# A change to a kernel

A Trainium2 kernel in raw Bass for eight cores. Each change is traced through the code before it is run; then its result is given, and at the end why.

## The inputs

From the reference program:

~~~python
kernel_name = 'mk_sandwich_d1_jaxref_2048_b9476f'
def setup_inputs(seed: int = 0):
    np.random.seed(seed)
    _w = jnp.asarray
    def _L0_attn_setup():
        import jax, jax.numpy as jnp
        import numpy as np
        EMBED_DIM = 2048
        NUM_Q_HEADS = 16
        NUM_KV_HEADS = 4
        HEAD_DIM = EMBED_DIM // NUM_Q_HEADS
        MAX_POS = 4096
        BASE_THETA = 10000.0
        def _precompute_rope(head_dim, base_theta, context_length):
            k = np.arange(0, head_dim, 2)[:head_dim // 2].astype(np.float32)
            inv_freq = 1.0 / base_theta ** (k / head_dim)
            positions = np.arange(context_length, dtype=np.float32)
            angles = positions[:, None] * inv_freq[None, :]
            angles = np.concatenate([angles, angles], axis=-1)
            return (jnp.asarray(np.cos(angles)), jnp.asarray(np.sin(angles)))
        def _apply_rope(x, cos, sin):
            S = x.shape[2]
            H = x.shape[3]
            x1 = x[..., :H // 2]
            x2 = x[..., H // 2:]
            c = cos[:S][None, None, :, :]
            s = sin[:S][None, None, :, :]
            rotated = jnp.concatenate([-x2, x1], axis=-1)
            return (x * c + rotated * s).astype(x.dtype)
        key = jax.random.key(seed)
        kx, kq, kk, kv, ko = jax.random.split(key, 5)
        B, S, D = (2, 2048, EMBED_DIM)
        kv_dim = HEAD_DIM * NUM_KV_HEADS
        std = 0.02
        return {'x': jax.random.normal(kx, (B, S, D), dtype=jnp.float32), 'Wq': jax.random.normal(kq, (D, D), dtype=jnp.float32) * std, 'Wk': jax.random.normal(kk, (kv_dim, D), dtype=jnp.float32) * std, 'Wv': jax.random.normal(kv, (kv_dim, D), dtype=jnp.float32) * std, 'Wo': jax.random.normal(ko, (D, D), dtype=jnp.float32) * std}
    _L0_attn_in = _L0_attn_setup()
    def _L0_ffn_setup():
        import jax, jax.numpy as jnp
        import numpy as np
        EPS = 1e-08
        def _quantize(w):
            gamma = jnp.mean(jnp.abs(w))
            return jnp.clip(jnp.round(w / (gamma + EPS)), -1.0, 1.0)
        def _bitlinear(x, w):
            return jnp.matmul(x, _quantize(w).T)
        key = jax.random.key(seed)
        k1, k2, k3, k4 = jax.random.split(key, 4)
        d, h = (2048, 5632)
        x = jax.random.normal(k1, (4, 2048, d), dtype=jnp.float32)
        w1 = jax.random.normal(k2, (h, d), dtype=jnp.float32)
        w2 = jax.random.normal(k3, (h, d), dtype=jnp.float32)
        w3 = jax.random.normal(k4, (d, h), dtype=jnp.float32)
        return {'x': x, 'w1': w1, 'w2': w2, 'w3': w3}
    _L0_ffn_in = _L0_ffn_setup()
    _d = {
        "L0_attn_x": _L0_attn_in["x"],
        "L0_attn_Wq": _L0_attn_in["Wq"],
        "L0_attn_Wk": _L0_attn_in["Wk"],
        "L0_attn_Wv": _L0_attn_in["Wv"],
        "L0_attn_Wo": _L0_attn_in["Wo"],
        "L0_ffn_w1": _L0_ffn_in["w1"],
        "L0_ffn_w2": _L0_ffn_in["w2"],
        "L0_ffn_w3": _L0_ffn_in["w3"],
    }
    _x0 = _d["L0_attn_x"]
    _d["L0_attn_x"] = jax.random.normal(jax.random.fold_in(jax.random.key(seed), 1), (16, 2048, 2048), dtype=_x0.dtype)
    del _x0
    return _d
~~~

## The kernel

This version passes the check below. Parts that the changes do not touch are left out, as marked.

~~~python
import math
from contextlib import ExitStack
import numpy as np
import ml_dtypes
import concourse.bass as bass
import concourse.mybir as mybir
from concourse.bass_utils import run_bass_kernel_spmd
F32 = mybir.dt.float32
BF16 = mybir.dt.bfloat16
F16 = mybir.dt.float16
F8 = mybir.dt.float8e4
AF = mybir.ActivationFunctionType
ALU = mybir.AluOpType
AX = mybir.AxisListType
N_CORES = 8
P = 128
NB, S, D, HD, NQ, NKV, HF = 2, 2048, 2048, 128, 16, 4, 5632
KV = NKV * HD
GRP = NQ // NKV
TT = S // P
DC = D // P
NT = NB * TT
NST = 4
HP = HF // P // 2
HH = HF // 2
NU3 = 4 * HP
SCALE = 1.0 / math.sqrt(HD)
CSHIFT = 30.0
EPS = 1e-5
QEPS = 1e-8
KB = 1024
STEPS = [(h, qg) for h in range(NQ) for qg in range(4)]
NSTEP = len(STEPS)
PAIRS = []
FIRST = []
for _s, (_h, _qg) in enumerate(STEPS):
    FIRST.append(len(PAIRS))
    PAIRS += [(_s, "off", 2 * _j) for _j in range(2 * _qg)]
    PAIRS += [(_s, "da", 4 * _qg), (_s, "db", 4 * _qg + 2)]
NPAIR = len(PAIRS)
FIRST.append(NPAIR)
PAIR_COLS = {"off": 1024, "da": 896, "db": 384}
ATT_RING = 6
PRODS = [(1, 0), (6, 1), (7, 2), (5, 3), (2, 0), (4, 2), (3, 3)]
LHS = {1: 4, 2: 5, 3: 3, 4: 6, 5: 2, 6: 0, 7: 1}
RHS = {1: 4, 2: 5, 3: 6, 4: 3, 5: 0, 6: 1, 7: 2}
NU = 2 * HP
NGU = 2 * NU
NG = NGU // 2
G_AT = [[i for i in range(NG) if i * 60 // NG == st] for st in range(NSTEP)]
G_UP_TO = [sum(len(x) for x in G_AT[:st + 1]) for st in range(NSTEP)]
THR_AT = {31: 0, 61: 1}
EARLY_AT = {(62, 2): (TT, 0), (62, 4): (TT, 1), (63, 1): (TT + 1, 0), (63, 4): (TT + 1, 1)}
P_LATE = 12
Q_FIRST = [(mat, p, half) for p in range(P_LATE) for mat in range(2) for half in range(2)]
Q_LATE = [(mat, p, half) for p in range(P_LATE, HP) for mat in range(2) for half in range(2)]
QD_UNITS = Q_FIRST[1::3]
QA_UNITS = [u for i, u in enumerate(Q_FIRST) if i % 3 != 1]
assert len(QD_UNITS) == NQ and len(QA_UNITS) == 2 * NQ
SIGNS_AFTER = [(0, 1), (1, 2), (1, 3), (1, 4)]
Q_INNER = [{}, {2: 2, 3: 5}, {3: 3, 4: 3, 5: 3}, {3: 2, 4: 2, 5: 2, 6: 2, 7: 2}]
class Sem:
    def __init__(self, nc, stack, name, step=1):
        self.h = stack.enter_context(nc.semaphore(name))
        self.step = step
    def up(self):
        return self.h, self.step
    def ge(self, k):
        assert k > 0
        return self.h, k * self.step
class Mem:
    def __init__(self, nc, stack, ins, out):
        self.ins, self.out = ins, out
        self.ps = stack.enter_context(nc.psum_tensor("PS", [P, 4096], F32))
        self.lo = 20480
        self.hi = nc.SBUF_PARTITION_SIZE_BYTES - 32
        self.arena = nc.alloc_sbuf_tensor_at("ARENA", [P, self.hi - self.lo], mybir.dt.uint8, offset=self.lo)
        def dt(name, shape, dtype):
            return nc.dram_tensor(name, shape, dtype, kind="Internal").ap()
        self.wo_h = dt("wo_h", [DC, P, D], BF16)
        self.oT_h = dt("oT_h", [NB, NQ, P, S], BF16)
        self.y_h = dt("y_h", [NT * P, D], F32)
        self.xT_h = dt("xT_h", [NST, 2, 2, P, 8, 512], F16)
        self.wv_h = dt("wv_h", [2, HP, 2, P, 7 * 512], F8)
        self.w3v_h = dt("w3v_h", [2, 7, P, HP, 512], F8)
        self.hv_h = dt("hv_h", [NST, 7, 4, P, HP, P], F16)
        self.f_h = dt("f_h", [NT * P, 1024], F32)
        self.thr_h = dt("thr_h", [4, 1], F32)
        o = 0
        self.ident = self.sb(o, [P, P], BF16)
        self.ident16 = self.sb(o + 256, [P, P], F16)
        self.mask = self.sb(o + 512, [P, P], BF16)
        o = 768
        self.c_eps = self.sb(o, [P, 1], F32)
        self.c_eps16 = self.sb(o + 4, [P, 1], F32)
        self.c_ncs = self.sb(o + 8, [P, 1], F32)
        self.c_zero = self.sb(o + 12, [P, 1], F32)
        self.thr = self.sb(o + 16, [P, 4], F32)
        self.nthr = self.sb(o + 32, [P, 4], F32)
        self.gs = self.sb(o + 48, [P, 4], F32)
        self.gsum = self.sb(o + 64, [1, 8], F32)
        self.rec = [self.sb(o + 96 + 16 * i, [P, 4], F32) for i in range(2)]
        self.bn = [self.sb(o + 128 + 96 * i, [P, 4, 6], F32) for i in range(4)]
        self.mv = [self.sb(o + 512 + 8 * i, [P, 2], F32) for i in range(4)]
        self.lnv = [self.sb(o + 544 + 4 * i, [P, 1], F32) for i in range(4)]
        self.rstd = [self.sb(o + 560 + 4 * i, [P, 1], F32) for i in range(4)]
        self.nmr = [self.sb(o + 576 + 4 * i, [P, 1], F32) for i in range(2)]
        o = 1536
        self.gpart = self.sb(o, [P, NGU], F32)
        self.gpart3 = self.sb(o + 4 * NGU, [P, NU3], F32)
        o = 2304
        self.cos = self.sb(o, [P, S], F16)
        self.ssin = self.sb(o + 4 * KB, [P, S], F16)
        a0 = o + 8 * KB
        self.ln1T = self.sb(a0, [P, DC, S], F16)
        o = a0 + 64 * KB
        self.kT = self.sb(o, [P, NKV, S], BF16)
        self.vaug = self.sb(o + 16 * KB, [P, NKV, TT, HD + 1], BF16)
        o += 16 * KB + 16512
        self.qT = [self.sb(o + 4 * KB * i, [P, S], BF16) for i in range(2)]
        self.wq = [self.sb(o + 8 * KB + 4 * KB * i, [P, DC, P], BF16) for i in range(2)]
        self.att = [self.sb(o + 16 * KB + 2 * KB * i, [P, 1024], BF16) for i in range(ATT_RING)]
        self.onrm = [self.sb(o + 28 * KB + KB * i, [P, 4, P], BF16) for i in range(2)]
        self.oTs = [self.sb(o + 30 * KB + KB * i, [P, 512], BF16) for i in range(2)]
        self.rtmp = self.sb(o + 32 * KB, [P, 512], BF16)
        o += 33 * KB
        bg = o
        self.wk = self.sb(bg, [P, NKV, DC, HD], BF16)
        self.wv = self.sb(bg + 16 * KB, [P, DC, KV], BF16)
        self.sga = [self.sb(bg + 8 * KB * i, [P, 2048], F16) for i in range(2)]
        self.sgc = [self.sb(bg + 4 * KB + 8 * KB * i, [P, 2048], F16) for i in range(2)]
        self.var = [self.sb(bg + 16 * KB + 8 * KB * i, [P, 8, 512], F16) for i in range(2)]
        o += 32 * KB
        xo = o
        self.xa = [self.sb(xo + i, [P, D], F32) for i in (0, 8 * KB, 24 * KB)]
        self.rawd = [self.sb(xo + 16 * KB, [P, 2048], F32), self.xa[2]]
        self.ln1 = [self.sb(xo + 16 * KB + 4 * KB * i, [P, D], F16) for i in range(2)]
        self.wo = self.sb(a0, [P, DC, D], BF16)
        o = a0 + 64 * KB
        self.oTl = [self.sb(o + 8 * KB * i, [P, NQ, 256], BF16) for i in range(2)]
        self.yp = self.sb(o + 16 * KB, [P, D], F32)
        self.ys = [self.sb(o + 24 * KB + 8 * KB * i, [P, D], F32) for i in range(2)]
        self.xst = [self.sb(x, [P, DC, 256], F16) for x in (o + 48 * KB + 256, o + 40 * KB)]
        self.oTl0 = self.sb(o + 24 * KB + 16512, [P, NQ, 256], BF16)
        o3 = a0 + 120 * KB + 512
        o4 = a0 + 160 * KB + 512
        assert o4 <= xo
        at0 = [o3, o3 + 8 * KB, o3 + 16 * KB, a0, o3 + 24 * KB, o3 + 32 * KB, a0 + 8 * KB]
        at1 = [a0 + 80 * KB + 8 * KB * i for i in range(5)] + [o4, o4 + 8 * KB]
        self.xv = [[self.sb(x, [P, 8, 512], F16) for x in at] for at in (at0, at1)]
        self.wr = [self.sb(x, [P, 2, 7, 4, P], F8) for x in (xo + 24 * KB, a0 + 64 * KB, a0 + 72 * KB)]
        self.varu = self.sb(a0 + 16 * KB, [P, 8, 512], F16)
        o = a0 + 24 * KB
        self.p1 = self.sb(o, [P, 512], F32)
        self.p7 = self.sb(o + 2 * KB, [P, 512], F32)
        self.u = self.sb(o + 4 * KB, [P, 512], F32)
        self.w = self.sb(o + 6 * KB, [P, 512], F32)
        self.hst = self.sb(o + 8 * KB, [P, 8, 4, 2, P], F16)
        self.c1 = self.sb(o + 24 * KB, [P, 3, 512], F32)
        self.c2 = self.sb(o + 30 * KB, [P, 3, 512], F32)
        self.sig = self.sb(o + 36 * KB, [P, 512], F32)
        self.ru = [self.sb(o4 + 8 * KB * i, [P, 2048], F32) for i in range(2)]
        o = o4 + 16 * KB
        self.raw3 = [self.sb(o + 4 * KB * i, [P, 1024], F32) for i in range(2)]
        o = 2304
        self.sgu = [self.sb(o + 4 * KB * i, [P, 2048], F16) for i in range(2)]
        self.sg3a = self.sb(o, [P, 1024], F16)
        self.sg3c = self.sb(o + 2 * KB, [P, 1024], F16)
        self.var3 = self.sb(o + 4 * KB, [P, 8, 256], F16)
        d0 = 2304
        wat = {4: d0, 1: d0 + 11 * KB, 2: o3, 0: o3 + 11 * KB, 5: o3 + 22 * KB,
               3: d0 + 24 * KB, 6: d0 + 35 * KB}
        self.w3 = [self.sb(wat[i], [P, HP, 512], F8) for i in range(7)]
        hs = 5632
        hat = [o3 + 33 * KB, o4 + 16 * KB, xo + 24 * KB]
        o = d0 + 46 * KB
        hat += [o + hs * i for i in range(8)]
        o += hs * 8
        self.hr = [self.sb(x, [P, HP, P], F16) for x in hat]
        self.fb = [self.sb(o + 8 * KB * i, [P, 2, 1024], F32) for i in range(2)]
        self.gb = [self.sb(o + 16 * KB + 4 * KB * i, [P, 1024], F32) for i in range(2)]
# ... lines 182 to 200 left out
    def f(self, bank, width=512):
        return self.ps[:, bank * 512:bank * 512 + width]
    def h(self, bank, dtype, width):
        return self.ps[:].bitcast(dtype)[:, bank * 1024:bank * 1024 + width]
class Sems:
    def __init__(self, nc, stack):
        def one(name, step=1):
            return Sem(nc, stack, name, step)
# ... lines 209 to 290 left out
def kv_index(b, tq, g):
    return (b * 4 + tq) * 4 + g
def rope_done_k(b, tq, g):
    return 4 * (b * 80 + tq * 4 + g + 1)
def rope_done_q(b, h, qg):
    return 4 * (b * 80 + 16 + h * 4 + qg + 1)
def q_index(b, h, qg):
    return b * 64 + h * 4 + qg
NQU = NST * HP
NHR = 11
def kv_order(b, tq):
    if b == 0 and tq == 0:
        return [("K", g) for g in range(NKV)] + [("V", g) for g in range(NKV)]
    return [(k, g) for g in range(NKV) for k in ("K", "V")]
UV_SLOT = {4: 0, 2: 1, 6: 2, 5: 3, 0: 4, 1: 5, 3: 6}
def late_job(q, slot):
    if 1 <= q <= 4:
        return 3 * (q - 1) + slot
    i = 12 + 2 * (q - 5) + slot // 2
    return i if slot != 1 and q >= 5 and i < len(Q_LATE) else None
def gamma_job(q, slot):
    i = 3 * (q - 19) + slot
    return i if 0 <= i < NU3 else None
def quant_job(q, slot):
    i = 3 * (q - 52) + slot
    return i if 0 <= i < NU3 else None
THR3_AT = 49
W3_AT = NQU - 6
def d_token(i):
    return (i // 4) * 1024 + (i % 4) * P
def sync_program(e, m, s):
    ins = m.ins
    def x_tile(t):
        if t >= 3:
            e.wait_ge(*s.l1n.ge(t - 2))
        b, i = divmod(t, TT)
        if t == TT:
            e.wait_ge(*s.ga.ge(NG))
            e.wait_ge(*s.gd.ge(NG))
        e.dma_start(m.xa[t % 3][:], ins["x"][b, i * P:(i + 1) * P, :]).then_inc(*s.ld_xa[t % 3].up())
# ... lines 331 to 336 left out
    for b in range(NB):
        for st, (h, qg) in enumerate(STEPS):
            n = b * NSTEP + st
            if b == 0 and st == NSTEP - 4:
                for t in range(TT, TT + 3):
                    x_tile(t)
            e.wait_ge(*s.oc.ge(n + 1))
            e.dma_start(m.oT_h[b, h, :, qg * 512:(qg + 1) * 512], m.oTs[n % 2][:]).then_inc(*s.st_o[n % 2].up())
            if b == 0 and st >= NSTEP - 3:
                x_tile(TT + 3 + st - (NSTEP - 3))
            if b == 1 and st == NSTEP - 5:
                e.wait_ge(*s.qp.ge(2 * 64))
                e.wait_ge(*s.st_o[0].ge(NSTEP // 2))
                e.wait_ge(*s.st_o[1].ge(NSTEP // 2))
                e.dma_start(m.oTl0[:], m.oT_h[0, :, :, 0:256].rearrange("h p t -> p h t")).then_inc(*s.ld_o0.up())
                e.wait_ge(*s.wo_c.ge(DC))
# ... lines 353 to 359 left out
    def o_load(k):
        b, i = divmod(k, 8)
        if k >= 3:
            e.wait_ge(*s.wop.ge(4 * 2 * (k - 1)))
        e.dma_start(m.oTl[k % 2][:], m.oT_h[b, :, :, i * 256:(i + 1) * 256].rearrange("h p t -> p h t")
                    ).then_inc(*s.ld_o[k % 2].up())
    def xr_load(g):
        b, i = divmod(g, TT)
        if g >= 2:
            e.wait_ge(*s.yv.ge(4 * (g - 1)))
        e.dma_start(m.xa[g % 2][:], ins["x"][b, i * P:(i + 1) * P, :]).then_inc(*s.ld_xr[g % 2].up())
    def y_keep(g):
        e.wait_ge(*s.ya.ge(g + 1))
        e.dma_start(m.y_h[g * P:(g + 1) * P, :], m.ys[g % 2][:]).then_inc(*s.st_y[g % 2].up())
    def x_store(g):
        st, th, c0 = g // 8, g % 8 // 4, (g - 1) % 4 * P
        k = g // 2
        e.wait_ge(*s.ev3.ge(2 * (g + 1)))
        for kh in range(2):
            e.dma_start(m.xT_h[st, kh, th, :, :, c0:c0 + 256], m.xst[k % 2][:, 8 * kh:8 * kh + 8, :]
                        ).then_inc(*s.st_x[k % 2].up())
    e.wait_ge(*s.sqa.ge(2 * NQ))
    xr_load(0)
    xr_load(1)
    e.wait_ge(*s.av.ge(2 * NPAIR))
    o_load(1)
    o_load(2)
    e.wait_ge(*s.st_o[0].ge(NSTEP))
    e.wait_ge(*s.st_o[1].ge(NSTEP))
    for g in range(NT):
        if g % 2 == 0 and g >= 4 and g // 2 + 1 < NT // 2:
# ... lines 391 to 411 left out
        st, p = divmod(q, HP)
# ... lines 413 to 458 left out
def xv_load(e, m, s, st, k):
    for i in range(2):
        e.wait_ge(*s.st_x[i].ge(4 * (st + 1)))
    if st >= 2:
        e.wait_ge(*s.up.ge(14 * HP * (st - 1)))
    xv = m.xv[st % 2]
    at, kh, th = ((4, 0, 0), (2, 0, 1), (6, 1, 1))[k]
    e.dma_start(xv[UV_SLOT[at]][:], m.xT_h[st, kh, th]).then_inc(*s.ld_xv[st % 2].up())
def x21_load(e, m, s, st):
    e.dma_start(m.xv[st % 2][UV_SLOT[5]][:], m.xT_h[st, 1, 0]).then_inc(*s.ld_x21[st % 2].up())
def w_load(e, m, s, k):
    q, mat = divmod(k, 2)
    if k >= 3:
        e.wait_ge(*s.up.ge(7 * (k - 2)))
    if P_LATE <= q < HP:
        e.wait_ge(*s.st_vu.ge(4 * (q - P_LATE) + 2 * mat + 2))
    for half in range(2):
        e.dma_start(m.wr[k % 3][:, half].rearrange("p a b c -> p (a b c)"), m.wv_h[mat, q % HP, half]
                    ).then_inc(*s.ld_w[k % 3].up())
def h_store(e, m, s, q):
    st, p = divmod(q, HP)
    e.wait_ge(*s.uv.ge(16 * (q + 1)))
    for a in range(7):
        e.dma_start(m.hv_h[st, a, :, :, p - 1:p + 1, :].rearrange("i p k t -> p i (k t)"),
                    m.hst[:, a].rearrange("p i k t -> p i (k t)")).then_inc(*s.st_h.up())
def h_load(e, m, s, k):
    r, k7 = divmod(k, 7)
    i = r % 16
    if k >= NHR:
        e.wait_ge(*s.dn.ge(k - NHR + 1))
    e.dma_start(m.hr[k % NHR][:], m.hv_h[i // 4, LHS[PRODS[k7][0]], i % 4]).then_inc(*s.ld_h[k % NHR].up())
def f_store(e, m, s, r):
    t0 = d_token(r)
    e.wait_ge(*s.da.ge(3 * r + 3))
    e.wait_ge(*s.dv.ge(5 * r + 5))
    e.dma_start(m.f_h[t0:t0 + P, :], m.fb[r % 2][:, 0, :]).then_inc(*s.st_f[r % 2].up())
    e.dma_start(m.f_h[t0 + 512:t0 + 512 + P, :], m.fb[r % 2][:, 1, :]).then_inc(*s.st_f[r % 2].up())
def y_store(e, m, s, r):
    t0 = d_token(r - 16)
    for half in range(2):
        b, t = divmod(t0 + 512 * half, S)
        e.wait_ge(*s.fo.ge(2 * (r - 16) + half + 1))
        e.dma_start(m.out[b, t:t + P, :], m.yl[half][:].rearrange("p a b -> p (a b)")
                    ).then_inc(*s.st_out[half].up())
def gpsimd_program(e, m, s):
    ins = m.ins
    def wq_load(i):
        if i >= 2:
            e.wait_ge(*s.qp.ge(4 * (i - 1)))
        e.dma_start(m.wq[i % 2].rearrange("p a b -> p (a b)"), ins["wq"][i % NQ]).then_inc(*s.ld_wq[i % 2].up())
    def unit(u):
        mat, r = divmod(u, NU)
        return (mat,) + divmod(r, 2)
    def a_load(i):
        mat, p, half = unit(2 * i) if i < NG else QA_UNITS[i - NG]
        if 2 <= i < NG + 2:
            e.wait_ge(*s.ga.ge(i - 1))
        elif i >= NG + 2:
            e.wait_ge(*s.sqa.ge(i - 1 - NG))
        e.dma_start(m.xa[i % 2][:], ins["w12"][mat, p, half]).then_inc(*s.ld_ra[i % 2].up())
    def d_load(i):
        mat, p, half = unit(2 * i + 1) if i < NG else QD_UNITS[i - NG]
        if 2 <= i < NG + 2:
            e.wait_ge(*s.gd.ge(i - 1))
        elif i >= NG + 2:
            e.wait_ge(*s.vqd.ge(7 * (i - 2 - NG) + 2))
        e.dma_start(m.rawd[i % 2][:], ins["w12"][mat, p, half]).then_inc(*s.ld_rd[i % 2].up())
    def v_store(var, u, landed):
        mat, p, half = u
        e.dma_start(m.wv_h[mat, p, half], var[:, 0:7, :].rearrange("p a b -> p (a b)")).then_inc(*landed.up())
# ... lines 529 to 551 left out
    for st, (h, qg) in enumerate(STEPS):
        if qg == 0:
            wq_load(h + 2)
        while n < G_UP_TO[min(st + 1, NSTEP - 1)]:
            a_load(n)
            d_load(n)
# ... lines 558 to 560 left out
        if st in THR_AT:
# ... lines 562 to 581 left out
    def ru_load(i):
        mat, p, half = Q_LATE[i]
        if i >= 2:
            e.wait_ge(*s.squ.ge(i - 1))
        e.dma_start(m.ru[i % 2][:], ins["w12"][mat, p, half]).then_inc(*s.ld_ru[i % 2].up())
    def r3_load(i):
        if i >= 2:
            if i - 2 < NU3:
                e.wait_ge(*s.g3a.ge(i - 1))
            else:
                e.wait_ge(*s.s3.ge(i - 1 - NU3))
        e.dma_start(m.raw3[i % 2][:], ins["w3"][i % NU3]).then_inc(*s.ld_r3[i % 2].up())
    def v3_store(i):
        j, k, sub = i // (2 * HP), i // 2 % HP, i % 2
        e.wait_ge(*s.q3.ge(4 * (i + 1)))
        e.dma_start(m.w3v_h[j, :, :, k, sub * 256:(sub + 1) * 256].rearrange("a p c -> p a c"),
                    m.var3[:, 0:7, :]).then_inc(*s.st_v3.up())
# ... lines 599 to 616 left out
    def f_and_y(r):
        for half in range(2):
            tok = d_token(r - 16) + 512 * half
            e.dma_start(m.gb[half][:], m.f_h[tok:tok + P, :]).then_inc(*s.ld_g[half].up())
        for half in range(2):
            tok = d_token(r - 16) + 512 * half
            if r > 16:
                e.wait_ge(*s.st_out[half].ge(r - 16))
            e.dma_start(m.yl[half][:].rearrange("p a b -> p (a b)"), m.y_h[tok:tok + P, :]
                        ).then_inc(*s.ld_y[half].up())
# ... lines 627 to 637 left out
def tensor_program(e, m, s):
    def transposes(ln, bank, half, done):
        for k in range(8):
            dc = 8 * half + k
            mm = e.transpose(m.h(bank, F16, 1024)[:, k * P:(k + 1) * P], ln[:, dc * P:(dc + 1) * P], m.ident16[:])
        mm.then_inc(*done.up())
    def transposes1(t):
        e.wait_ge(*s.l1n.ge(t + 1))
        if t == TT + 2:
            e.wait_ge(*s.oc.ge(NSTEP))
        if t >= 1:
            e.wait_ge(*s.ev1.ge(2 * t))
        for half in range(2):
            transposes(m.ln1[t % 2], 6 + half, half, s.tp1)
    def transposes_early(t, half):
        if half == 0:
            e.wait_ge(*s.l1n.ge(t + 1))
        if t == TT and half == 0:
            e.wait_ge(*s.rope.ge(rope_done_q(0, NQ - 1, 3)))
        else:
            e.wait_ge(*s.ev1.ge(2 * t + half))
        transposes(m.ln1[t % 2], 6, half, s.tp1)
    def transposes3(g):
        e.wait_ge(*s.l3v.ge(3 * (g + 1)))
        if g >= 1:
            e.wait_ge(*s.ev3.ge(2 * g))
        else:
            e.wait_ge(*s.oc.ge(2 * NSTEP))
        for half in range(2):
            transposes(m.ln1[g % 2], 6 + half, half, s.tp3)
    def kv(b):
        t0 = b * TT
        if b == 0:
            e.wait_ge(*s.ld_c.ge(3))
        else:
            e.wait_ge(*s.ex.ge(NPAIR))
        for t in range(t0 + 2 * b, t0 + 4):
            transposes1(t)
        before = []
        for tq in range(4):
            e.wait_ge(*s.ev1.ge(2 * (t0 + 4 * tq + 4)))
            for kind, g in kv_order(b, tq):
                j = len(before)
                if j >= 4:
                    k0, q0, g0 = before[j - 4]
                    if k0 == "K":
                        e.wait_ge(*s.rope.ge(rope_done_k(b, q0, g0)))
                    else:
                        e.wait_ge(*s.vcp.ge(16 * b + 4 * q0 + g0 + 1))
                if tq == 0:
                    if kind == "K":
                        e.wait_ge(*s.ld_wk[g].ge(1))
                    else:
                        e.wait_ge(*s.ld_wv.ge(1))
                if kind == "K":
                    for dc in range(DC):
                        mm = e.matmul(m.f(j % 4), m.wk[:, g, dc, :], m.ln1T[:, dc, tq * 512:(tq + 1) * 512],
                                      start=dc == 0, stop=dc == DC - 1)
                    mm.then_inc(*s.kp.up())
                else:
                    t = 4 * tq + g
                    for dc in range(DC):
                        mm = e.matmul(m.f(j % 4), m.ln1T[:, dc, t * P:(t + 1) * P], m.wv[:, dc, :],
                                      start=dc == 0, stop=dc == DC - 1)
                    mm.then_inc(*s.vp.up())
                    if tq < 3:
                        transposes1(t0 + t + 4)
                before.append((kind, tq, g))
    def q_proj(b, h, qg, d0, d1):
        i = b * NQ + h
        bank = 7 if h == 0 and qg % 2 else 6
        if d0 == 0:
            if qg == 0:
                e.wait_ge(*s.ld_wq[i % 2].ge(i // 2 + 1))
            if h == 0:
                if qg < 2:
                    e.wait_ge(*s.ev1.ge(2 * TT * (b + 1)))
                else:
                    e.wait_ge(*s.rope.ge(rope_done_q(b, 0, qg - 2)))
            elif h == 1 and qg == 0:
                e.wait_ge(*s.rope.ge(rope_done_q(b, 0, 2)))
            elif qg:
                e.wait_ge(*s.rope.ge(rope_done_q(b, h, qg - 1)))
            else:
                e.wait_ge(*s.rope.ge(rope_done_q(b, h - 1, 3)))
        for dc in range(d0, d1):
            mm = e.matmul(m.f(bank), m.wq[i % 2][:, dc, :], m.ln1T[:, dc, qg * 512:(qg + 1) * 512],
                          start=dc == 0, stop=dc == DC - 1)
        if d1 == DC:
            mm.then_inc(*s.qp.up())
    def scores(b, n):
        st, kind, kt = PAIRS[n]
        h, qg = STEPS[st]
        if n == 0:
            e.wait_ge(*s.rope.ge(rope_done_k(b, 3, 3)))
            e.wait_ge(*s.vcp.ge(TT * (b + 1)))
        if n == FIRST[st]:
            e.wait_ge(*s.rope.ge(rope_done_q(b, h, qg)))
        if n >= 2:
            e.wait_ge(*s.ex.ge(b * NPAIR + n - 1))
        kT = m.kT[:, h // GRP]
        q = m.qT[h % 2][:, qg * 512:(qg + 1) * 512]
        bank = 2 * (n % 2)
        if kind == "off":
            e.matmul(m.f(bank), kT[:, kt * P:(kt + 1) * P], q, start=True, stop=True)
            mm = e.matmul(m.f(bank + 1), kT[:, kt * P + P:kt * P + 2 * P], q, start=True, stop=True)
        elif kind == "da":
            e.matmul(m.f(bank), kT[:, kt * P:(kt + 1) * P], q, start=True, stop=False, skip_group_check=True)
            e.matmul(m.f(bank + 1, 384), kT[:, kt * P + P:kt * P + 2 * P], q[:, P:512], start=True, stop=False,
                     skip_group_check=True)
            e.matmul(m.f(bank, P), m.ident[:], m.mask[:], start=False, stop=True, skip_group_check=True)
            mm = e.matmul(m.f(bank + 1, P), m.ident[:], m.mask[:], start=False, stop=True, skip_group_check=True)
        else:
            ps = m.f(bank)
            e.matmul(ps[:, 0:256], kT[:, kt * P:(kt + 1) * P], q[:, 256:512], start=True, stop=False,
                     skip_group_check=True)
            e.matmul(ps[:, 256:384], kT[:, kt * P + P:kt * P + 2 * P], q[:, 384:512], start=False, stop=False,
                     skip_group_check=True)
            e.matmul(ps[:, 0:P], m.ident[:], m.mask[:], start=False, stop=False, skip_group_check=True)
            mm = e.matmul(ps[:, 256:384], m.ident[:], m.mask[:], start=False, stop=True, skip_group_check=True)
        mm.then_inc(*s.sc.up())
    def avs(b, n):
        st, kind, kt = PAIRS[n]
        h, qg = STEPS[st]
        e.wait_ge(*s.ex.ge(b * NPAIR + n + 1))
        if n == FIRST[st] and b * NSTEP + st:
            e.wait_ge(*s.nv.ge(2 * (b * NSTEP + st)))
        att = m.att[(b * NPAIR + n) % ATT_RING]
        at = 0
        for k in range(2):
            q0 = {"off": 0, "da": k, "db": 2 + k}[kind]
            for qt in range(q0, 4):
                bank, c = 4 + qt // 2, qt % 2 * (HD + 1)
                mm = e.matmul(m.f(bank)[:, c:c + HD + 1], att[:, at:at + P], m.vaug[:, h // GRP, kt + k, :],
                              start=kt + k == 0 and qt % 2 == 0, stop=kt + k == 4 * qg + qt, skip_group_check=True)
                at += P
        mm.then_inc(*s.av.up())
    def o_transposes(b, st):
        n = b * NSTEP + st
        e.wait_ge(*s.nv.ge(2 * (n + 1)))
        if st == 0:
            e.wait_ge(*s.rope.ge(rope_done_q(b, 0, 3)))
        if n:
            e.wait_ge(*s.oc.ge(n))
        for qt in range(4):
            mm = e.transpose(m.h(7, BF16, 512)[:, qt * P:(qt + 1) * P], m.onrm[n % 2][:, qt, :], m.ident[:])
        mm.then_inc(*s.ot.up())
    def attention(b):
        for qg in range(4):
            q_proj(b, 0, qg, 0, DC)
        scores(b, 0)
        scores(b, 1)
        for n in range(NPAIR + 1):
            if n >= 1:
                avs(b, n - 1)
            if n + 2 < NPAIR:
                scores(b, n + 2)
            if n == NPAIR:
                break
            st = PAIRS[n][0]
            h, qg = STEPS[st]
            k = n - FIRST[st]
            if k == 0 and st:
                h0, qg0 = STEPS[st - 1]
                if h0 + 1 < NQ:
                    q_proj(b, h0 + 1, qg0, sum(Q_INNER[qg0].values()), DC)
            if k in Q_INNER[qg] and h + 1 < NQ:
                d0 = sum(v for i, v in Q_INNER[qg].items() if i < k)
                q_proj(b, h + 1, qg, d0, d0 + Q_INNER[qg][k])
            if st and k == 1:
                o_transposes(b, st - 1)
            if b == 0 and (st, k) in EARLY_AT:
                transposes_early(*EARLY_AT[st, k])
        o_transposes(b, NSTEP - 1)
    def out_proj():
        e.wait_ge(*s.ex.ge(2 * NPAIR))
        e.wait_ge(*s.nv.ge(2 * 2 * NSTEP))
        for g in range(NT):
            k = g // 2
            o = m.oTl[k % 2] if k else m.oTl0
            if k == 0:
                e.wait_ge(*s.ld_o0.ge(1))
            elif g % 2 == 0:
                e.wait_ge(*s.ld_o[k % 2].ge((k + 1) // 2))
            for seg in range(4):
                n = 4 * g + seg
                if g == 0:
                    e.wait_ge(*s.ld_wo[seg].ge(1))
                if n >= 6:
                    e.wait_ge(*s.yv.ge(n - 5))
                for h in range(NQ):
                    mm = e.matmul(m.f(n % 6), o[:, h, g % 2 * P:g % 2 * P + P],
                                  m.wo[:, h, seg * 512:(seg + 1) * 512], start=h == 0, stop=h == NQ - 1)
                mm.then_inc(*s.wop.up())
            if g >= 1:
                transposes3(g - 1)
    def up_proj():
        for q in range(NQU):
            st, p = divmod(q, HP)
            xv = m.xv[st % 2]
            for mat in range(2):
                k = 2 * q + mat
                e.wait_ge(*s.ld_w[k % 3].ge(2 * (k // 3 + 1)))
                wr = m.wr[k % 3]
                for prod, bank in PRODS:
                    up_waits(q, mat, prod)
                    for kk in range(8):
                        mm = e.matmul(m.f(4 * mat + bank), wr[:, kk // 4, LHS[prod], kk % 4, :],
                                      xv[UV_SLOT[RHS[prod]]][:, kk, :], start=prod in (1, 6, 7, 5) and kk == 0,
                                      stop=kk == 7, skip_group_check=True)
                    mm.then_inc(*s.up.up())
                if q == 0 and mat == 0:
                    transposes3(NT - 1)
    def up_waits(q, mat, prod):
        st, p = divmod(q, HP)
        if p == 0 and mat == 0:
            if prod == 1:
                e.wait_ge(*s.ld_xv[st % 2].ge(3 * (st // 2 + 1)))
            if prod == 6:
                e.wait_ge(*s.xt.ge(4 * st + 3))
            if prod == 2:
                e.wait_ge(*s.ld_x21[st % 2].ge(st // 2 + 1))
            if prod == 4:
                e.wait_ge(*s.xt.ge(4 * st + 4))
        if q == 0:
            if prod == 1:
                e.wait_ge(*s.yv.ge(4 * NT))
            if mat == 1 and prod == 7:
                e.wait_ge(*s.ev3.ge(2 * NT))
        elif prod == 1:
            if mat == 0:
                e.wait_ge(*s.ua.ge(6 * (q - 1) + 3))
            else:
                e.wait_ge(*s.uv.ge(16 * (q - 1) + 8))
        elif prod == 6:
            e.wait_ge(*s.uv.ge(16 * (q - 1) + (6 if mat else 1)))
        elif prod == 7:
            e.wait_ge(*s.uv.ge(16 * (q - 1) + (9 if mat else 3)))
        elif prod == 5:
            e.wait_ge(*s.uv.ge(16 * (q - 1) + (11 if mat else 5)))
        if prod == 2:
            e.wait_ge(*s.ua.ge(6 * q + (5 if mat else 1)))
        elif prod == 4:
            e.wait_ge(*s.ua.ge(6 * q + (6 if mat else 2)))
        elif prod == 3:
            e.wait_ge(*s.uv.ge(16 * q + (7 if mat else 2)))
    def down_proj():
        e.wait_ge(*s.uv.ge(16 * (NQU - 1) + 12))
        e.wait_ge(*s.ua.ge(6 * NQU))
        for r in range(32):
            j, i = divmod(r, 16)
            for k7, (prod, bank) in enumerate(PRODS):
                k = 7 * r + k7
                e.wait_ge(*s.ld_h[k % NHR].ge(k // NHR + 1))
                if i == 0:
                    e.wait_ge(*s.ld_w3[RHS[prod]].ge(j + 1))
                if r >= 2 and prod == 1:
                    e.wait_ge(*s.da.ge(3 * (r - 2) + 3))
                if r >= 2 and prod == 6:
                    e.wait_ge(*s.dv.ge(5 * (r - 2) + 1))
                if r >= 2 and prod == 7:
                    e.wait_ge(*s.dv.ge(5 * (r - 2) + 3))
                if r >= 2 and prod == 5:
                    e.wait_ge(*s.dv.ge(5 * (r - 2) + 5))
                if prod == 2:
                    e.wait_ge(*s.da.ge(3 * r + 1))
                if prod == 4:
                    e.wait_ge(*s.da.ge(3 * r + 2))
                if prod == 3:
                    e.wait_ge(*s.dv.ge(5 * r + 2))
                for kk in range(HP):
                    mm = e.matmul(m.f(4 * (r % 2) + bank), m.hr[k % NHR][:, kk, :], m.w3[RHS[prod]][:, kk, :],
                                  start=prod in (1, 6, 7, 5) and kk == 0, stop=kk == HP - 1, skip_group_check=True)
                mm.then_inc(*s.dn.up())
    for b in range(NB):
        kv(b)
        attention(b)
    out_proj()
    up_proj()
    down_proj()
def vector_program(e, m, s):
    def stats1(t):
        e.wait_ge(*s.ld_xa[t % 3].ge(t // 3 + 1))
        for c in range(4):
            bn = e.bn_stats(m.bn[t % 2][:, c, :], m.xa[t % 3][:, c * 512:(c + 1) * 512])
        bn.then_inc(*s.l1s.up())
        e.wait_ge(*s.l1s.ge(2 * t + 1))
        e.bn_aggr(m.mv[t % 2][:], m.bn[t % 2][:]).then_inc(*s.l1s.up())
    def norm1(t):
        e.wait_ge(*s.l1a.ge(2 * (t + 1)))
        if t >= 2:
            e.wait_ge(*s.tp1.ge(2 * (t - 1)))
        e.tensor_scalar(m.ln1[t % 2][:], m.xa[t % 3][:], m.mv[t % 2][:, 0:1], m.rstd[t % 2][:],
                        ALU.subtract, ALU.mult).then_inc(*s.l1n.up())
    def rope(n, src, dst, cols):
        h2 = HD // 2
        e.tensor_mul(dst, src, m.cos[:, cols]).then_inc(*s.rope.up())
        if n:
            e.wait_ge(*s.rope.ge(4 * n))
        e.tensor_mul(m.rtmp[0:h2, :], src[h2:HD], m.ssin[0:h2, cols]).then_inc(*s.rope.up())
        e.tensor_mul(m.rtmp[h2:HD, :], src[0:h2], m.ssin[h2:HD, cols]).then_inc(*s.rope.up())
        e.wait_ge(*s.rope.ge(4 * n + 3))
        e.tensor_add(dst, dst, m.rtmp[:]).then_inc(*s.rope.up())
    def rope_k(b, tq, g):
        j = [(4 * q + x[1], i + 8 * q) for q in range(4) for i, x in enumerate(kv_order(b, q)) if x[0] == "K"]
        bank = dict(j)[4 * tq + g] % 4
        cols = slice(tq * 512, (tq + 1) * 512)
        e.wait_ge(*s.kp.ge(kv_index(b, tq, g) + 1))
        rope(b * 80 + tq * 4 + g, m.f(bank), m.kT[:, g, cols], cols)
    def rope_q(b, h, qg):
        cols = slice(qg * 512, (qg + 1) * 512)
        e.wait_ge(*s.qp.ge(q_index(b, h, qg) + 1))
        rope(b * 80 + 16 + h * 4 + qg, m.f(7 if h == 0 and qg % 2 else 6), m.qT[h % 2][:, cols], cols)
# ... lines 951 to 969 left out
    def normalise(b, st):
        n = b * NSTEP + st
        av = m.ps[:, 4 * 512:6 * 512].rearrange("p (a c) -> p a c", a=2)[:, :, 0:2 * (HD + 1)]
        av = av.rearrange("p a (t d) -> p a t d", t=2)
        rec = m.rec[n % 2].rearrange("p (a t d) -> p a t d", a=2, t=2)
        e.wait_ge(*s.av.ge(b * NPAIR + FIRST[st + 1]))
        e.reciprocal(rec, av[:, :, :, HD:HD + 1]).then_inc(*s.nv.up())
        e.wait_ge(*s.nv.ge(2 * n + 1))
        if n >= 2:
            e.wait_ge(*s.ot.ge(n - 1))
        e.tensor_mul(m.onrm[n % 2].rearrange("p (a t) d -> p a t d", a=2), av[:, :, :, 0:HD],
                     rec.to_broadcast((P, 2, 2, HD))).then_inc(*s.nv.up())
    def unit_abs(i):
        e.wait_ge(*s.ld_rd[i % 2].ge(i // 2 + 1))
        e.reduce_sum(m.gpart[:, 2 * i + 1:2 * i + 2], m.rawd[i % 2][:], axis=AX.X, apply_absolute_value=True
                     ).then_inc(*s.gd.up())
    def unit_sums(v, done, at):
        e.wait_ge(*done.ge(at))
        e.tensor_add(v[:, 2], v[:, 7], v[:, 6]).then_inc(*done.up())
        e.tensor_sub(v[:, 1], v[:, 4], v[:, 7]).then_inc(*done.up())
        e.wait_ge(*done.ge(at + 1))
        e.tensor_sub(v[:, 0], v[:, 2], v[:, 4]).then_inc(*done.up())
        e.wait_ge(*done.ge(at + 3))
        e.tensor_sub(v[:, 3], v[:, 5], v[:, 0]).then_inc(*done.up())
    def unit_from_signs(i):
        v = m.var[1]
        e.wait_ge(*s.sqa.ge(i + 1))
        if i:
            e.wait_ge(*s.st_va.ge(i))
        e.tensor_add(v[:, 4:8].rearrange("p a b -> p (a b)"), m.sga[i % 2][:], m.sgc[i % 2][:]).then_inc(*s.vqa.up())
        unit_sums(v, s.vqa, 5 * i + 1)
# ... lines 1001 to 1018 left out
    def threshold_sum(mat):
        e.wait_ge(*s.ga.ge(NG // 2 * (mat + 1)))
        e.wait_ge(*s.gd.ge(NG // 2 * (mat + 1)))
        e.reduce_sum(m.gs[:, mat:mat + 1], m.gpart[:, mat * NU:(mat + 1) * NU], axis=AX.X).then_inc(*s.gsv.up())
# ... lines 1023 to 1025 left out
        for st, (h, qg) in enumerate(STEPS):
# ... lines 1027 to 1166 left out
    def down_proj():
        for r in range(32):
            j, i = divmod(r, 16)
            B = 4 * (r % 2)
# ... lines 1171 to 1180 left out
            if 2 <= r < 18:
                e.wait_ge(*s.st_f[r % 2].ge(2 * (r // 2)))
            e.tensor_add(fb[:, 1, 0:512], m.f(B + 2), m.du[:]).then_inc(*s.dv.up())
            e.wait_ge(*s.da.ge(3 * r + 2))
            e.wait_ge(*s.dv.ge(5 * r + 2))
            e.tensor_add(fb[:, 1, 512:1024], m.dw[:], m.dp7[:]).then_inc(*s.dv.up())
            e.wait_ge(*s.dn.ge(7 * r + 7))
            e.tensor_add(fb[:, 0, 512:1024], m.f(B + 3), m.du[:]).then_inc(*s.dv.up())
            if j:
                last_norm(r)
    def last_norm(r):
        x = r - 16
        fb = m.fb[r % 2]
        e.wait_ge(*s.da.ge(3 * r + 3))
        e.wait_ge(*s.dv.ge(5 * r + 5))
        for half in range(2):
            e.wait_ge(*s.ld_g[half].ge(x + 1))
            gb = m.gb[half]
            e.bn_stats(m.bn[half][:, 0, :], fb[:, half, 0:512])
            e.bn_stats(m.bn[half][:, 1, :], fb[:, half, 512:1024])
            e.bn_stats(m.bn[half][:, 2, :], gb[:, 0:512])
            e.bn_stats(m.bn[half][:, 3, :], gb[:, 512:1024]).then_inc(*s.l4v.up())
            e.wait_ge(*s.l4v.ge(10 * x + 2 * half + 1))
            e.bn_aggr(m.mv[half][:], m.bn[half][:]).then_inc(*s.l4v.up())
        for half in range(2):
            gb, yl = m.gb[half], m.yl[half]
            mean, rstd = m.mv[half][:, 0:1], m.rstd[half][:]
            e.wait_ge(*s.l4a.ge(2 * (2 * x + half + 1)))
            e.tensor_scalar(fb[:, half, :], fb[:, half, :], mean, rstd, ALU.subtract, ALU.mult
                            ).then_inc(*s.l4v.up())
            e.tensor_scalar(gb[:], gb[:], mean, rstd, ALU.subtract, ALU.mult).then_inc(*s.l4v.up())
            e.wait_ge(*s.ld_y[half].ge(x + 1))
            e.wait_ge(*s.l4v.ge(10 * x + 4 + 3 * half + 1))
            e.tensor_add(yl[:, :, 512:1024], yl[:, :, 512:1024],
                         fb[:, half, :].rearrange("p (a b) -> p a b", a=2)).then_inc(*s.l4v.up())
            e.wait_ge(*s.l4v.ge(10 * x + 4 + 3 * half + 2))
            e.tensor_add(yl[:, :, 0:512], yl[:, :, 0:512],
                         gb[:].rearrange("p (a b) -> p a b", a=2)).then_inc(*s.fo.up())
    e.memset(m.c_eps[:], EPS).then_inc(*s.mset.up())
    e.memset(m.c_eps16[:], 16 * EPS).then_inc(*s.mset.up())
    e.memset(m.c_ncs[:], -CSHIFT).then_inc(*s.mset.up())
    e.memset(m.c_zero[:], 0.0).then_inc(*s.mset.up())
    e.memset(m.vaug[:, :, :, HD:HD + 1], 1.0).then_inc(*s.mset.up())
    for b in range(NB):
        kv(b)
        attention(b)
    out_proj()
    up_proj()
    down_proj()
def scalar_program(e, m, s):
    def ln_exp(k, var, go, up, n, eps):
        e.activation(m.lnv[k][:], var, AF.Ln, bias=eps).then_inc(*up.up())
        e.wait_ge(*up.ge(2 * n + 1))
        e.activation(m.rstd[k][:], m.lnv[k][:], AF.Exp, scale=-0.5).then_inc(*up.up())
    def ln_exp1(t):
        e.wait_ge(*s.l1s.ge(2 * (t + 1)))
        ln_exp(t % 2, m.mv[t % 2][:, 1:2], s.l1s, s.l1a, t, EPS)
    def evict1(t, halves=(0, 1)):
        c0 = t % TT * P
        for half in halves:
            bank = 6 if t in (TT, TT + 1) else 6 + half
            e.wait_ge(*s.tp1.ge(2 * t + half + 1))
            e.copy(m.ln1T[:, 8 * half:8 * half + 8, c0:c0 + P],
                   m.h(bank, F16, 1024).rearrange("p (a b) -> p a b", a=8)).then_inc(*s.ev1.up())
    def v_copy(b, tq, g):
        j = kv_order(b, tq).index(("V", g)) + 8 * tq
        e.wait_ge(*s.vp.ge(b * TT + 4 * tq + g + 1))
        e.copy(m.vaug[:, :, 4 * tq + g, 0:HD], m.f(j % 4).rearrange("p (g d) -> p g d", g=NKV)
               ).then_inc(*s.vcp.up())
    def kv(b):
        t0 = b * TT
        if b == 0:
            ln_exp1(t0)
        for t in range(t0 + 2 * b, t0 + 4):
            ln_exp1(t + 1)
            evict1(t)
        for tq in range(4):
            for g in range(NKV):
                t = 4 * (tq + 1) + g
                if t + 1 < TT:
                    ln_exp1(t0 + t + 1)
                v_copy(b, tq, g)
                if t < TT:
                    evict1(t0 + t)
    def o_copy(b, st):
        n = b * NSTEP + st
        e.wait_ge(*s.ot.ge(n + 1))
        if n >= 2:
            e.wait_ge(*s.st_o[n % 2].ge(n // 2))
        e.copy(m.oTs[n % 2][:], m.h(7, BF16, 512)).then_inc(*s.oc.up())
    def unit_abs(i):
        e.wait_ge(*s.ld_ra[i % 2].ge(i // 2 + 1))
        e.activation(m.xa[i % 2][:], m.xa[i % 2][:], AF.Abs, accum_out=m.gpart[:, 2 * i:2 * i + 1]).then_inc(*s.ga.up())
    def unit_signs(i, part):
        k, mat = NG + i, QA_UNITS[i][0]
        if part == 0:
            if i == 0:
                e.wait_ge(*s.thr_g.ge(6))
            if i >= 2:
                e.wait_ge(*s.vqa.ge(5 * (i - 2) + 1))
            e.wait_ge(*s.ld_ra[k % 2].ge(k // 2 + 1))
        dst, th = (m.sga[i % 2], m.nthr) if part < 2 else (m.sgc[i % 2], m.thr)
        cols = slice(part % 2 * 1024, part % 2 * 1024 + 1024)
        sign = e.activation(dst[:, cols], m.xa[k % 2][:, cols], AF.Sign, bias=th[:, mat:mat + 1])
        if part == 3:
            sign.then_inc(*s.sqa.up())
    def attention(b):
        copied = 0
        for n in range(NPAIR):
            G = b * NPAIR + n
            st, kind, _ = PAIRS[n]
            h, qg = STEPS[st]
            k = n - FIRST[st]
            cols = PAIR_COLS[kind]
            e.wait_ge(*s.sc.ge(G + 1))
            if G >= ATT_RING:
                e.wait_ge(*s.av.ge(G - ATT_RING + 1))
            at = 2 * (n % 2) * 512
            e.activation(m.att[G % ATT_RING][:, 0:cols], m.ps[:, at:at + cols], AF.Exp, scale=SCALE,
                         bias=-CSHIFT).then_inc(*s.ex.up())
            if n == FIRST[copied + 1] + 3:
                o_copy(b, copied)
                copied += 1
            if b == 0:
                if k == 1 and st:
                    for i in G_AT[st - 1]:
                        unit_abs(i)
                if st > NSTEP - 4 and k == 1:
                    ln_exp1(TT + st - (NSTEP - 3))
                if (st, k - 2) in EARLY_AT:
                    evict1(EARLY_AT[st, k - 2][0], (EARLY_AT[st, k - 2][1],))
                elif st == NSTEP - 1 and k == 0:
                    evict1(TT, (1,))
            elif k in SIGNS_AFTER[qg]:
                unit_signs(2 * h + qg // 2, 2 * (qg % 2) + SIGNS_AFTER[qg].index(k))
        while copied < NSTEP:
            o_copy(b, copied)
            copied += 1
    def evict3(g):
        if g % 2 == 0 and g >= 4:
            e.wait_ge(*s.st_x[g // 2 % 2].ge(2 * (g // 4)))
        c0 = g % 2 * P
        for half in range(2):
            e.wait_ge(*s.tp3.ge(2 * g + half + 1))
            e.copy(m.xst[g // 2 % 2][:, 8 * half:8 * half + 8, c0:c0 + P],
                   m.h(6 + half, F16, 1024).rearrange("p (a b) -> p a b", a=8)).then_inc(*s.ev3.up())
    def out_proj():
        for g in range(NT):
            e.wait_ge(*s.l2v.ge(3 * g + 2))
            ln_exp(2, m.mv[2][:, 1:2], s.l2v, s.l2a, g, EPS)
            if g >= 1:
                evict3(g - 1)
            e.wait_ge(*s.l2v.ge(3 * g + 3))
            if g >= 2:
                e.wait_ge(*s.st_y[g % 2].ge(g // 2))
            e.activation(m.ys[g % 2][:], m.yp[:], AF.Identity, bias=m.nmr[g % 2][:]).then_inc(*s.ya.up())
            e.wait_ge(*s.l3v.ge(3 * g + 2))
            ln_exp(3, m.mv[3][:, 1:2], s.l3v, s.l3a, g, EPS)
    def w3_slot(q, slot):
        i = late_job(q, slot)
        if i is not None:
            mat = Q_LATE[i][0]
            e.wait_ge(*s.ld_ru[i % 2].ge(i // 2 + 1))
            if i:
                e.wait_ge(*s.vqu.ge(5 * (i - 1) + 1))
            e.activation(m.sgu[0][:], m.ru[i % 2][:], AF.Sign, bias=m.nthr[:, mat:mat + 1])
            e.activation(m.sgu[1][:], m.ru[i % 2][:], AF.Sign, bias=m.thr[:, mat:mat + 1]).then_inc(*s.squ.up())
        i = gamma_job(q, slot)
        if i is not None:
            e.wait_ge(*s.ld_r3[i % 2].ge(i // 2 + 1))
            e.activation(m.raw3[i % 2][:], m.raw3[i % 2][:], AF.Abs, accum_out=m.gpart3[:, i:i + 1]
                         ).then_inc(*s.g3a.up())
        i = quant_job(q, slot)
        if i is not None:
            k = NU3 + i
            if i == 0:
                e.wait_ge(*s.thr_g.ge(9))
            else:
                e.wait_ge(*s.g3v.ge(i))
            e.wait_ge(*s.ld_r3[k % 2].ge(k // 2 + 1))
            e.activation(m.sg3a[:], m.raw3[k % 2][:], AF.Sign, bias=m.nthr[:, 2:3])
            e.activation(m.sg3c[:], m.raw3[k % 2][:], AF.Sign, bias=m.thr[:, 2:3]).then_inc(*s.s3.up())
    def up_proj():
        for q in range(NQU):
            e.wait_ge(*s.up.ge(14 * q + 1))
            if q:
                e.wait_ge(*s.uv.ge(16 * (q - 1) + 6))
            e.copy(m.p1[:], m.f(0)).then_inc(*s.ua.up())
            e.wait_ge(*s.up.ge(14 * q + 3))
            if q:
                e.wait_ge(*s.uv.ge(16 * (q - 1) + 10))
            e.copy(m.p7[:], m.f(2)).then_inc(*s.ua.up())
            w3_slot(q, 0)
            e.wait_ge(*s.up.ge(14 * q + 5))
            e.activation(m.sig[:], m.f(0), AF.Sigmoid, scale=0.5).then_inc(*s.ua.up())
            if q == 0:
                evict3(NT - 1)
            e.wait_ge(*s.uv.ge(16 * q + 5))
            c1 = m.c1[:].rearrange("p a b -> p (a b)")
            e.activation(c1, c1, AF.Sigmoid, scale=0.5).then_inc(*s.ua.up())
            e.wait_ge(*s.up.ge(14 * q + 8))
            e.copy(m.p1[:], m.f(4)).then_inc(*s.ua.up())
            w3_slot(q, 1)
            e.wait_ge(*s.up.ge(14 * q + 10))
            e.wait_ge(*s.uv.ge(16 * q + 4))
            e.copy(m.p7[:], m.f(6)).then_inc(*s.ua.up())
            w3_slot(q, 2)
    def down_proj():
        for r in range(32):
            B = 4 * (r % 2)
            e.wait_ge(*s.dn.ge(7 * r + 1))
            if r:
                e.wait_ge(*s.dv.ge(5 * (r - 1) + 1))
            e.copy(m.dp1[:], m.f(B)).then_inc(*s.da.up())
            if r >= 17:
                last_exp(r - 17)
            e.wait_ge(*s.dn.ge(7 * r + 3))
            if r:
                e.wait_ge(*s.dv.ge(5 * (r - 1) + 4))
            e.copy(m.dp7[:], m.f(B + 2)).then_inc(*s.da.up())
            e.wait_ge(*s.dn.ge(7 * r + 5))
            if 2 <= r < 18:
                e.wait_ge(*s.st_f[r % 2].ge(2 * (r // 2)))
            elif r >= 18:
                e.wait_ge(*s.fo.ge(2 * (r - 18) + 2))
            e.copy(m.fb[r % 2][:, 0, 0:512], m.f(B)).then_inc(*s.da.up())
        last_exp(15)
    def last_exp(x):
        for half in range(2):
            e.wait_ge(*s.l4v.ge(10 * x + 2 * half + 2))
            ln_exp(half, m.mv[half][:, 1:2], s.l4v, s.l4a, 2 * x + half, 16 * EPS)
    e.wait_ge(*s.mset.ge(5))
    for b in range(NB):
        kv(b)
        attention(b)
    out_proj()
    up_proj()
    down_proj()
def host_constants():
    k = np.arange(0, HD, 2)[:HD // 2].astype(np.float32)
    inv_freq = 1.0 / 10000.0 ** (k / HD)
    angles = np.arange(4096, dtype=np.float32)[:, None] * inv_freq[None, :]
    angles = np.concatenate([angles, angles], axis=-1)
    cos = np.cos(angles)[:S].astype(np.float32)
    sin = np.sin(angles)[:S].astype(np.float32)
    ssin = np.concatenate([-sin[:, :HD // 2], sin[:, HD // 2:]], axis=1)
    pp, cc = np.meshgrid(np.arange(P), np.arange(P), indexing="ij")
    mask = np.where(pp > cc, np.float32(-1e30), np.float32(0.0))
# ... lines 1429 to 1431 left out
def build_nc():
    nc = bass.Bass("TRN2", target_bir_lowering=False)
    def inp(name, shape, dtype=F32):
        return nc.dram_tensor(name, shape, dtype, kind="ExternalInput").ap()
# ... lines 1436 to 1441 left out
    out = nc.dram_tensor("out", [NB, S, D], F32, kind="ExternalOutput").ap()
# ... lines 1443 to 1451 left out
            def _(e):
                sync_program(e, m, s)
            @block.gpsimd
            def _(e):
                gpsimd_program(e, m, s)
            @block.tensor
            def _(e):
                tensor_program(e, m, s)
            @block.vector
            def _(e):
                vector_program(e, m, s)
            @block.scalar
            def _(e):
                scalar_program(e, m, s)
    return nc
def host_layout(wq, wk, wv, wo, w1, w2, w3):
    def heads(w, n):
        return np.ascontiguousarray(w.reshape(n, HD, DC, P).transpose(0, 3, 2, 1)).reshape(n, P, DC * HD)
    def up_blocks(w):
        v = w.reshape(2, HP, P, 2, 2, 4, P).transpose(1, 4, 6, 0, 3, 5, 2).reshape(HP, 2, P, 4, 4 * P)
        return v[:, :, :, [0, 1, 3, 2], :].reshape(HP, 2, P, 4 * 512)
    def down_blocks(w):
        v = w.reshape(2, 2, 2, 256, 2, HP, P).transpose(1, 5, 2, 6, 4, 0, 3).reshape(NU3, P, 4, 256)
        return np.ascontiguousarray(v[:, :, [0, 2, 3, 1], :]).reshape(NU3, P, 4 * 256)
# ... lines 1476 to 1482 left out
    def f32(a):
        return np.ascontiguousarray(np.asarray(a, np.float32))
# ... lines 1485 to 1492 left out
~~~

## The check

Each version is built for the chip and then run in the instruction-level simulator with its race detector on. The run must end, and the outputs must be finite and agree with the reference within bounds. A version can fail by a data race, a semaphore race, a deadlock, NaN or inf, wrong values, a read of memory that it has not written, or a refusal by the build. The simulator fills memory that was never written with NaN and refuses most reads of bytes that still belong to an earlier tile. The race detector takes semaphore waits and drains, with what follows from them, as order. Queue order serves between TensorE's matmuls and transposes, except in the row-tile case below; on another engine it does not order a compute instruction's write after an earlier compute instruction's read, whatever the distance. It also counts as data races, when nothing orders them, two engines on one PSUM bank and 32-partition quadrant, reads included; two matmuls from different row tiles of one tiling mode into one bank and quadrant; and two Pool instructions in which different Q7 cores both read or both write the same 16 partitions, the cores being counted from each operand's start partition. A wait on an engine's compute instruction covers its earlier compute instructions. Most reads of SBUF or PSUM bytes last written under another tensor's name are refused, padding included.

## Change 1, to the kernel above

~~~diff
--- before.py
+++ after.py
@@ -58,7 +58,7 @@
 QA_UNITS = [u for i, u in enumerate(Q_FIRST) if i % 3 != 1]
 assert len(QD_UNITS) == NQ and len(QA_UNITS) == 2 * NQ
 SIGNS_AFTER = [(0, 1), (1, 2), (1, 3), (1, 4)]
-Q_INNER = [{}, {2: 2, 3: 5}, {3: 3, 4: 3, 5: 3}, {3: 2, 4: 2, 5: 2, 6: 2, 7: 2}]
+Q_INNER = [{}, {3: 7}, {4: 5, 5: 4}, {4: 2, 5: 2, 6: 3, 7: 3}]
 class Sem:
     def __init__(self, nc, stack, name, step=1):
         self.h = stack.enter_context(nc.semaphore(name))
@@ -787,25 +787,27 @@
             q_proj(b, 0, qg, 0, DC)
         scores(b, 0)
         scores(b, 1)
-        for n in range(NPAIR + 1):
-            if n >= 1:
-                avs(b, n - 1)
+        turned = 0
+        for n in range(NPAIR + 2):
+            if n >= 2:
+                avs(b, n - 2)
             if n + 2 < NPAIR:
                 scores(b, n + 2)
-            if n == NPAIR:
-                break
+            if n == FIRST[turned + 1] + 2 and turned < NSTEP - 1:
+                o_transposes(b, turned)
+                turned += 1
+            if n >= NPAIR:
+                continue
             st = PAIRS[n][0]
             h, qg = STEPS[st]
             k = n - FIRST[st]
-            if k == 0 and st:
+            if k == 1 and st:
                 h0, qg0 = STEPS[st - 1]
                 if h0 + 1 < NQ:
                     q_proj(b, h0 + 1, qg0, sum(Q_INNER[qg0].values()), DC)
             if k in Q_INNER[qg] and h + 1 < NQ:
                 d0 = sum(v for i, v in Q_INNER[qg].items() if i < k)
                 q_proj(b, h + 1, qg, d0, d0 + Q_INNER[qg][k])
-            if st and k == 1:
-                o_transposes(b, st - 1)
             if b == 0 and (st, k) in EARLY_AT:
                 transposes_early(*EARLY_AT[st, k])
         o_transposes(b, NSTEP - 1)
@@ -1298,7 +1300,7 @@
             at = 2 * (n % 2) * 512
             e.activation(m.att[G % ATT_RING][:, 0:cols], m.ps[:, at:at + cols], AF.Exp, scale=SCALE,
                          bias=-CSHIFT).then_inc(*s.ex.up())
-            if n == FIRST[copied + 1] + 3:
+            if n == FIRST[copied + 1] + 4:
                 o_copy(b, copied)
                 copied += 1
             if b == 0:
~~~

### Trace

1. Hunks in order.
 - `Q_INNER`: the d-chunk split of the interleaved Q projection (PSUM bank 6).
 - Tensor `attention`: AV lags by two pairs (`avs(b, n - 2)`, banks 4/5, `av`); loop length is `NPAIR + 2`; `o_transposes` (bank 7, `ot`) is driven by `turned`; the closing `q_proj` part moves from k==0 to k==1 (bank 6, `qp`).
 - Scalar `attention`: `o_copy` (bank 7 to `oTs`, `oc`) moves from `FIRST+3` to `FIRST+4`.

2. Chunk coverage. Steps of qg 0..3 hold 2, 4, 6, 8 pairs. qg=0: no inner part, then 0..16. qg=1: k=3 gives 0..7, then 7..16. qg=2: k=4 gives 0..5, k=5 gives 5..9, then 9..16. qg=3: k=4..7 give 0..2, 2..4, 4..7, 7..10, then 10..16. All keys exist, and each group has exactly one `dc == 0` start and one `d1 == DC` increment of `qp`. Every step has k=1, so the closing part always runs.

3. Loop ends. n=2 runs avs(0); n=320 and 321 run avs(318) and avs(319). All 320 run once, in order. `turned`: FIRST[1]+2=4, FIRST[2]+2=8, FIRST[3]+2=14, FIRST[4]+2=22, ..., FIRST[63]+2=314; step 63 is done by the call after the loop. Scalar: 6, 10, 16, 24, 26, ..., FIRST[63]+4=316, then the `while` copies step 63. The counts agree: 64 each.

4. Can the longer lag overrun the attention ring? exp G waits `av.ge(G - ATT_RING + 1)`, that is pair G-6. Tensor at n waits for exp n through scores(n+2) (`ex.ge(b*NPAIR + n + 1)`); avs up to n-2 are already issued. Exp n needs only pair n-6. No cycle, and a slot is not rewritten before its AV matmul signals.

5. Scores banks 0..3: scores(n+2) still waits for exp n, the previous user of the same pair of banks. Unchanged.

6. Banks 4/5. avs(FIRST[st]), now at n=FIRST[st]+2, waits `nv.ge(2*(b*NSTEP+st))`. normalise(st-1) needs `av` up to FIRST[st], which avs(FIRST[st]-1) supplies at n=FIRST[st]+1. The supplier precedes the waiter. The bank's accumulate order is the same sequence of matmuls, so the single start per bank keeps its meaning; the Trainium skill's PSUM page says a start clears bits over its own bank only, so bank 6 chunks and bank 7 transposes between them do no harm.

7. Bank 7. o_transposes(st) waits `nv` for its step and `oc.ge(n)` for the previous copy. Tightest case is a two-pair step: o_transposes(st) runs at FIRST[st]+4, and o_copy(st-1) at scalar FIRST[st]+4, after that exp. Is this a cycle? The exp needs scores(FIRST[st]+4), issued at n=FIRST[st]+2; the copy needs o_transposes(st-1), also at n=FIRST[st]+2. Both lie earlier in the tensor stream. It closes. At st 0, `rope_done_q(b, 0, 3)` still guards bank 7 against the head-0 projection.

8. `onrm` and `oTs`: normalise(n) waits `ot.ge(n - 1)`, so o_transposes(n-2) at FIRST[n-1]+2 is well before avs(FIRST[n+1]) needs it. o_copy waits `st_o` of n-2. Sync at b=0, st=60 waits `ga`/`gd` of NG before storing o(60); the last scalar sums come at st 60, k=1, before o_copy(62) depends on that store. No loop here.

9. Bank 6 between q_proj calls. The d0==0 call waits for the previous rope. For q_proj(h+1,1) at step (h,1), k=3, the previous projection finished at k=1 of that step, two iterations before. For h >= 1, q_proj(h+1,0) at (h,1), k=1 waits rope(h,3), whose projection ended at (h,0), k=1, two iterations before, and scores(FIRST[(h,0)]) waits rope(h,0), finished around step (h-1,1). qT: rope of head h+1 overwrites head h-1's tile after `qp`, and those scores are earlier TensorE instructions; matmuls complete in program order, so the wait covers them.

10. Early transposes. (62,2) waits `rope_done_q(0, 15, 3)`; that projection ends at st 60, k=1. ln1T columns evicted early are therefore past their last q_proj read. (63,1) waits `ev1` 34, that is evict1(16,1) at scalar st 63, k=0. At that iteration avs(FIRST[63]) has not run, but avs(FIRST[63]-1) has, so normalise(62) and whatever vector work follows can go on. (63,4) waits evict1(17,0) at (63,3), before the o_copy at k=4. All satisfied.

11. The shift of the closing q_proj gives a new dependence: at step (h,0) it now stands after scores(FIRST+3), which waits for exp FIRST+1. In batch 1 that exp follows `unit_signs(2h, 0)` at k=0, which waits for `ld_ra` and `vqa.ge(5*(i - 2) + 1)`. Could either depend on q_proj(h,3)? The `vqa` value comes from unit 2h-2, whose signs end at (h-1,1), k=2. `a_load` of unit 2h waits `sqa` of unit 2h-2, so it can be issued from (h-1,1) on. `wq_load` waits `qp` of q_proj(h,3) on the same gpsimd queue; if batch 1 placed the a_load behind it in step (h,0), a cycle would form. The batch-1 order of gpsimd and the vector `attention` order are left out. On the printed waits there are several steps of slack and no cycle.

12. In batch 0 the same gpsimd wait ends at tensor n=FIRST[st]+1; exp FIRST[st]+1 precedes `unit_abs` at k==1, and those units were loaded at earlier gpsimd steps. That closes.

13. Batch hand-over. kv(1) waits `ex.ge(NPAIR)` for banks 0..3, and `transposes1(18)` waits `oc.ge(NSTEP)` for bank 7. vaug and kT are rewritten after `vp`/`kp` of later matmuls, so avs(319) precedes them. Sync's `oTl0` over wq waits `qp.ge(128)`, reached at step 60, k=1. out_proj waits `nv` 256 and `ex` 640; `o_load` waits `av` 640.

14. Forecast: the printed changes keep every wait with its producer earlier. The riskiest access is bank 7 in o_transposes of a two-pair step, closed by `e.wait_ge(*s.oc.ge(n))` with the copy at FIRST+4. The remaining doubt is the unseen gpsimd order of step 11, a possible deadlock. A pass is expected.

Verdict before the run: it passes the check (chance of passing: 83 in 100).

### Result

The version deadlocked.

~~~text
DeadlockException: Deadlock detected!
simulate(): machine quiescent with 5 timeline(s) still parked — deadlock:
  Core 0: SP waits for ACT, ACT waits for DVE, DVE waits for SP.
  Core 0: SP is stuck at I-197 (EventSemaphore, just before kernel.py:344): oc (Sem193) is 59 and must be >= 60. ACT I-45903 (TensorCopy, kernel.py:1272) would add 1, but comes 9 instructions after I-45894, where ACT is stuck; 68 more instructions would add to it.
  Core 0: ACT is stuck at I-45894 (EventSemaphore, just before kernel.py:1234): l1s (Sem178) is 32 and must be >= 34. DVE I-36291 (BNStats, kernel.py:924) would add 1, but comes 4 instructions after I-36287, where DVE is stuck; 31 more instructions would add to it.
  Core 0: DVE is stuck at I-36287 (EventSemaphore, just before kernel.py:924): ld_xa1 (Sem108) is 80 and must be >= 96. SP I-202 (DMACopy, kernel.py:330) would add 16, but comes 5 instructions after I-197, where SP is stuck; 5 more instructions would add to it.
  Core 0: PL is stuck at I-2244 (EventSemaphore, just before kernel.py:531): gsv (Sem176) is 1 and must be >= 2. DVE I-36301 (TensorReduce, kernel.py:1024) would add 1, but comes 14 instructions after I-36287, where DVE is stuck; 1 more instruction would add to it.
  Core 0: PE is stuck at I-9355 (EventSemaphore, just before kernel.py:742): ex (Sem189) is 304 and must be >= 305. ACT I-45900 (Activation, kernel.py:1301) would add 1, but comes 6 instructions after I-45894, where ACT is stuck; 335 more instructions would add to it.
~~~

## Why change 1 failed

Another version passed the same check. Against the failing version:

~~~diff
--- before.py
+++ after.py
@@ -1307,7 +1307,7 @@
                 if k == 1 and st:
                     for i in G_AT[st - 1]:
                         unit_abs(i)
-                if st > NSTEP - 4 and k == 1:
+                if st > NSTEP - 4 and k == 3:
                     ln_exp1(TT + st - (NSTEP - 3))
                 if (st, k - 2) in EARLY_AT:
                     evict1(EARLY_AT[st, k - 2][0], (EARLY_AT[st, k - 2][1],))
~~~

In step 61 the scalar engine waits for statistics whose input can only be loaded after a copy that it issues later.

`STEPS` gives FIRST[60] = 300 and FIRST[61] = 302. `if n == FIRST[copied + 1] + 4:` puts o_copy(59) at n = 304. `if st > NSTEP - 4 and k == 1:` puts ln_exp1(16) at n = 303. It waits for `l1s` 34 and stops at 32. The vector engine must first run bn_stats for tile 16, which waits for `ld_xa1` 96 (tile 16 is load 6 of slot 1). Sync issues that load in `x_tile` at st = 60, after the store of step 59, whose wait needs `oc` 60. Only 59 copies have been made; the sixtieth comes 9 instructions after the one where ACT is parked. PE (`ex` 304, needs 305) and Pool (`gsv`) are stuck behind this cycle.

The passing kernel copied at FIRST[60] + 3 = 303, and that line stands above ln_exp1 in the same iteration. The repair's `k == 3` moves ln_exp1(16) to n = 305, after the copy at 304. This cures the cycle.

The rule follows from the code: each engine's program is in order, and a wait holds what follows it. The Trainium skill's PSUM page calls the ScalarE and VectorE queues strict FIFO. The cycle depends on no timing, so a chip would hang too (not run).

The trace in hindsight. Step 8 went wrong. It looked at sync around st = 60, named the `ga`/`gd` waits and o_copy(62), and ended "No loop here". It followed no other wait that stands before `x_tile(16)` in sync's stream. The load also stands behind sync's store of step 59 with `e.wait_ge(*s.oc.ge(n + 1))`, and the moved copy feeds exactly that count.

No step visited `ln_exp1(TT + st - (NSTEP - 3))`, printed just below the moved `o_copy`. Step 7 tested the delayed copy only against the exp and `o_transposes`; step 10 checked the early evictions but not the statistics they need. Its "All satisfied" is therefore false: the early transposes at (62,2) also wait for `l1n` 17, which needs ln_exp1(16). Step 14's claim that every wait keeps its producer earlier is false for the same reason, at the `l1s` 34 wait. Setting 302 + 1 beside 300 + 4 would have shown the inversion.

Step 8 also misplaces the last sums. NG = 44, and unit 43 falls in `G_AT[58]`, so they run at step 59, k = 1, not step 60.

The doubt kept in steps 11 and 14, the gpsimd order, was not the fault.

To carry over. When an engine's signalling instruction is moved later in its stream, list each wait on that engine that it now falls behind, and follow that wait's producer through the other queues, DMA issue order included, to see whether it needs the moved signal. Do this with real indices at the short steps, where an offset of 4 pairs runs into the next step.
